# A change to a kernel

A Trainium2 kernel in Tile for eight cores. Each change is traced through the code before it is run; then its result is given, and at the end why.

## The inputs

From the reference program:

~~~python
kernel_name = 'mk_prb_d2_jaxref_r8_4bf721'
~~~

The reference program's inputs, by name, type and shape, before any split over the cores:

~~~text
L0_attn_x: bfloat16 [2, 1024, 512]
L0_attn_Wqkv: bfloat16 [512, 384]
L0_attn_bqkv: bfloat16 [384]
L0_attn_Wo: bfloat16 [128, 512]
L0_attn_bo: bfloat16 [512]
L0_ffn_W_res: bfloat16 [16, 512]
L0_ffn_W_pre: bfloat16 [4, 512]
L0_ffn_W_post: bfloat16 [4, 512]
L0_ffn_H_res_base: bfloat16 [4, 4]
L0_ffn_H_pre_base: bfloat16 [4]
L0_ffn_H_post_base: bfloat16 [4]
L0_ffn_gate: bfloat16 [1]
L0_ffn_W_branch: bfloat16 [128, 128]
L1_attn_Wq: bfloat16 [4096, 512]
L1_attn_Wk_down: bfloat16 [256, 512]
L1_attn_Wv_down: bfloat16 [256, 512]
L1_attn_Wk_up: bfloat16 [1024, 256]
L1_attn_Wv_up: bfloat16 [1024, 256]
L1_attn_Wo: bfloat16 [512, 4096]
L1_ffn_weight: bfloat16 [512, 512]
L1_ffn_lora_A: bfloat16 [8, 512, 16]
L1_ffn_lora_B: bfloat16 [8, 16, 512]
L1_ffn_gw1: bfloat16 [32, 512]
L1_ffn_gb1: bfloat16 [32]
L1_ffn_ln_gamma: bfloat16 [32]
L1_ffn_ln_beta: bfloat16 [32]
L1_ffn_gw2: bfloat16 [8, 32]
L1_ffn_gb2: bfloat16 [8]
~~~

## The kernel

This version passes the check below.

~~~python
import ml_dtypes
import numpy as np
import concourse.bass as bass
from concourse import mybir
AL = mybir.AluOpType
AF = mybir.ActivationFunctionType
X = mybir.AxisListType.X
F32 = mybir.dt.float32
F16 = mybir.dt.float16
BF = mybir.dt.bfloat16
G8 = [list(range(8))]
ALL = ("core_a", "core_b", "hbm")
OUT_GROUPS = [(0, (0, 1, 2, 3)), (0, (4, 5, 6, 7)), (1, (7, 6, 5, 4)), (1, (3, 0)), (1, (2,)), (1, (1,))]
def input_shard_spec():
    return {
        "L0_attn_x": (None, ALL, None),
        "L1_attn_Wq": (ALL, None),
        "L1_attn_Wk_up": (ALL, None),
        "L1_attn_Wv_up": (ALL, None),
        "L1_attn_Wo": (None, ALL),
    }
def kernel(tc, ins, outs):
    nc = tc.nc
    V, A, G, PE, SP = nc.vector, nc.scalar, nc.gpsimd, nc.tensor, nc.sync
    out = outs[0]
    pid = SP.partition_id()
    eye = np.eye(128, dtype=np.float32)
    c_eye = nc.inline_tensor(eye, name="c_eye")
    c_idh = nc.inline_tensor(eye.astype(np.float16), name="c_idh")
    c_idb = nc.inline_tensor(eye.astype(ml_dtypes.bfloat16), name="c_idb")
    mask = np.zeros((128, 1024), np.float32)
    mask[:, 896:] = np.triu(np.full((128, 128), -1e30, np.float32), 1)
    c_mask = nc.inline_tensor(mask.astype(ml_dtypes.bfloat16), name="c_mask")
    c_sel = nc.inline_tensor(np.repeat(np.eye(8, dtype=np.float32)[:, None, :], 128, axis=1), name="c_sel")
    with tc.tile_pool(name="w", bufs=1) as wp, tc.tile_pool(name="wk", bufs=2) as wk, \
            tc.tile_pool(name="ps", bufs=1, space=bass.MemoryType.PSUM) as ps:
        def psS(shape, dt, name):
            return ps.tile(shape, dt, name=name, tag="S", bufs=2)
        def psT(shape, dt, name):
            return ps.tile(shape, dt, name=name, tag="T", bufs=2)
        def psO(shape, dt, name):
            return ps.tile(shape, dt, name=name, tag="O", bufs=1)
        def psR(shape, dt, name):
            return ps.tile(shape, dt, name=name, tag="R", bufs=1)
        xt = wp.tile([128, 2, 512], BF, name="xt")
        idb = wp.tile([128, 128], BF, name="idb")
        idh = wp.tile([128, 128], F16, name="idh")
        w24 = wp.tile([24, 512], BF, name="w24")
        b24 = wp.tile([128, 24], BF, name="b24")
        SP.dma_start(out=xt[:, 0, :], in_=ins["L0_attn_x"][0, :, :])
        A.dma_start(out=idb[:], in_=c_idb[:, :])
        SP.dma_start(out=xt[:, 1, :], in_=ins["L0_attn_x"][1, :, :])
        A.dma_start(out=w24[0:16, :], in_=ins["L0_ffn_W_res"][:, :])
        A.dma_start(out=w24[16:20, :], in_=ins["L0_ffn_W_pre"][:, :])
        A.preload_act_table_set("natural_log_exp_and_others")
        SP.dma_start(out=w24[20:24, :], in_=ins["L0_ffn_W_post"][:, :])
        SP.dma_start(out=b24[:, 0:16], in_=ins["L0_ffn_H_res_base"][:, :].flatten().partition_broadcast(128))
        SP.dma_start(out=b24[:, 16:20], in_=ins["L0_ffn_H_pre_base"][:].partition_broadcast(128))
        SP.dma_start(out=b24[:, 20:24], in_=ins["L0_ffn_H_post_base"][:].partition_broadcast(128))
        SP.dma_start(out=idh[:], in_=c_idh[:, :])
        wqkv = wp.tile([128, 4, 384], BF, name="wqkv")
        SP.dma_start(out=wqkv[:], in_=ins["L0_attn_Wqkv"][:, :].rearrange("(c p) n -> p c n", p=128))
        bqkv = wp.tile([128, 3], BF, name="bqkv")
        SP.dma_start(out=bqkv[:], in_=ins["L0_attn_bqkv"][:].rearrange("(t p) -> p t", p=128))
        gate = wp.tile([128, 1], BF, name="gate")
        SP.dma_start(out=gate[:], in_=ins["L0_ffn_gate"][:].partition_broadcast(128))
        wbr = wp.tile([128, 128], BF, name="wbr")
        SP.dma_start(out=wbr[:], in_=ins["L0_ffn_W_branch"][:, :])
        wo0 = wp.tile([128, 512], BF, name="wo0")
        SP.dma_start(out=wo0[:], in_=ins["L0_attn_Wo"][:, :])
        bo0 = wp.tile([1, 512], BF, name="bo0")
        SP.dma_start(out=bo0[:], in_=ins["L0_attn_bo"][:].unsqueeze(0))
        ident = wp.tile([128, 128], F32, name="ident")
        SP.dma_start(out=ident[:], in_=c_eye[:, :])
        nat = wp.tile([128, 16, 512], BF, name="nat", tag="big1")
        wqn, won, wfn, wkdn, wvdn = nat[:, 0:4, :], nat[:, 4:8, :], nat[:, 8:12, :], nat[:, 12:14, :], nat[:, 14:16, :]
        SP.dma_start(out=wqn, in_=ins["L1_attn_Wq"][:, :].rearrange("(h p) n -> p h n", p=128))
        SP.dma_start(out=wkdn, in_=ins["L1_attn_Wk_down"][:, :].rearrange("(h p) n -> p h n", p=128))
        SP.dma_start(out=wvdn, in_=ins["L1_attn_Wv_down"][:, :].rearrange("(h p) n -> p h n", p=128))
        wkun = wp.tile([128, 256], BF, name="wkun")
        SP.dma_start(out=wkun[:], in_=ins["L1_attn_Wk_up"][:, :])
        wvun = wp.tile([128, 256], BF, name="wvun")
        SP.dma_start(out=wvun[:], in_=ins["L1_attn_Wv_up"][:, :])
        SP.dma_start(out=won, in_=ins["L1_attn_Wo"][:, :].rearrange("(h p) n -> p h n", p=128))
        SP.dma_start(out=wfn, in_=ins["L1_ffn_weight"][:, :].rearrange("(h p) n -> p h n", p=128))
        loA = wp.tile([128, 4, 8, 16], BF, name="loA")
        for cb in range(4):
            SP.dma_start(out=loA[:, cb, :, :], in_=ins["L1_ffn_lora_A"][:, cb * 128:(cb + 1) * 128, :].rearrange("e p r -> p e r"))
        loB = wp.tile([128, 512], BF, name="loB")
        SP.dma_start(out=loB[:], in_=ins["L1_ffn_lora_B"][:, :, :].rearrange("e r o -> (e r) o"))
        gw1n = wp.tile([32, 512], BF, name="gw1n")
        SP.dma_start(out=gw1n[:], in_=ins["L1_ffn_gw1"][:, :])
        gw2n = wp.tile([8, 32], BF, name="gw2n")
        SP.dma_start(out=gw2n[:], in_=ins["L1_ffn_gw2"][:, :])
        gv = wp.tile([128, 3, 32], BF, name="gv")
        for k, nm in enumerate(("gb1", "ln_gamma", "ln_beta")):
            SP.dma_start(out=gv[:, k, :], in_=ins["L1_ffn_" + nm][:].partition_broadcast(128))
        gb2 = wp.tile([128, 8], BF, name="gb2")
        SP.dma_start(out=gb2[:], in_=ins["L1_ffn_gb2"][:].partition_broadcast(128))
        maskb = wp.tile([128, 1024], BF, name="maskb")
        SP.dma_start(out=maskb[:], in_=c_mask[:, :])
        sel = wp.tile([128, 8], F32, name="sel")
        SP.dma_start(out=sel[:], in_=c_sel[bass.ds(pid, 1), :, :].rearrange("o p e -> (o p) e"))
        mhalf = wp.tile([128, 4], F32, name="mhalf")
        G.memset(mhalf[:], -0.5)
        EPSR = 1.1920929e-07
        epst = wp.tile([128, 2], F32, name="epst")
        G.memset(epst[:, 0:1], EPSR * 1e-5)
        G.memset(epst[:, 1:2], 1e-5)
        mone = wp.tile([128, 1], F32, name="mone")
        G.memset(mone[:], -1.0)
        oneb = wp.tile([128, 128], BF, name="oneb")
        G.memset(oneb[:], 1.0)
        def rsqrt(dst, src, tmp, scale, eps):
            A.activation(out=tmp, in_=src, func=AF.Ln, scale=scale, bias=eps)
            return A.activation(out=dst, in_=tmp, func=AF.Exp, scale=-0.5)
        Rk = [wp.tile([128, 2, 4, 5], F32, name="Rk%d" % k) for k in range(2)]
        Uk = [wp.tile([128, 2, 4, 5], F32, name="Uk%d" % k) for k in range(2)]
        Sk = [wp.tile([128, 2, 4, 5], F32, name="Sk%d" % k) for k in range(2)]
        for k in range(2):
            G.memset(Rk[k][:], 0.0)
            G.memset(Uk[k][:], 0.0)
        w24T = wp.tile([128, 4, 24], BF, name="w24T")
        ptw = psT([128, 4, 24], BF, "ptw")
        for cb in range(4):
            PE.transpose(out=ptw[:, cb, :], in_=w24[:, cb * 128:(cb + 1) * 128], identity=idb[:24, :24])
        A.copy(out=w24T[:], in_=ptw[:])
        xbT = wp.tile([128, 4, 2, 128], BF, name="xbT")
        for b in range(2):
            pt = psS([128, 4, 128], BF, "pt")
            for cb in range(4):
                PE.transpose(out=pt[:, cb, :], in_=xt[:, b, cb * 128:(cb + 1) * 128], identity=idb[:])
            A.copy(out=xbT[:, :, b, :], in_=pt[:])
        lps = psR([128, 2, 24], F32, "lps")
        lw = psO([128, 24], F32, "lw")
        for cb in range(4):
            PE.matmul(lw[:], lhsT=oneb[:], rhs=w24T[:, cb, :], start=(cb == 0), stop=(cb == 3))
        w1s = wp.tile([128, 24], F32, name="w1s")
        A.copy(out=w1s[:], in_=lw[:])
        for b in range(2):
            for cb in range(4):
                PE.matmul(lps[:, b, :], lhsT=xbT[:, cb, b, :], rhs=w24T[:, cb, :], start=(cb == 0), stop=(cb == 3))
        st0 = wp.tile([128, 2, 6], F32, name="st0")
        mv0 = wp.tile([128, 2, 2], F32, name="mv0")
        for b in range(2):
            V.bn_stats(out=st0[:, b, :], in_=xt[:, b, :])
            V.bn_aggr(out=mv0[:, b, :], in_=st0[:, b, :])
        ve0 = wp.tile([128, 2, 2], F32, name="ve0")
        rq0 = wp.tile([128, 2, 2], F32, name="rq0")
        nm0 = wp.tile([128, 2], F32, name="nm0")
        V.tensor_scalar(out=nm0[:], in0=mv0[:, :, 0], scalar1=-1.0, scalar2=None, op0=AL.mult)
        rsqrt(rq0[:, 0, :], mv0[:, :, 1], ve0[:, 0, :], 1.0 + EPSR, epst[:, 0:1])
        lc = wp.tile([128, 2, 24], F32, name="lc")
        lg = wp.tile([128, 2, 24], F32, name="lg")
        for b in range(2):
            V.scalar_tensor_tensor(out=lc[:, b, :], in0=w1s[:], scalar=nm0[:, b:b + 1], in1=lps[:, b, :], op0=AL.mult, op1=AL.add)
        for b in range(2):
            V.scalar_tensor_tensor(out=lg[:, b, :], in0=lc[:, b, :], scalar=rq0[:, 0, b:b + 1], in1=b24[:], op0=AL.mult, op1=AL.add)
        rm = wp.tile([128, 2, 4], F32, name="rm")
        V.tensor_reduce(out=rm[:], in_=lg[:, :, 0:16].rearrange("p b (i j) -> p b i j", i=4), axis=X, op=AL.max)
        Zc = wp.tile([128, 2, 4, 4], F32, name="Zc")
        V.tensor_tensor(out=Zc[:], in0=lg[:, :, 0:16].rearrange("p b (i j) -> p b i j", i=4),
                        in1=rm[:].unsqueeze(3).to_broadcast([128, 2, 4, 4]), op=AL.subtract)
        cm = wp.tile([128, 2, 4], F32, name="cm")
        V.tensor_reduce(out=cm[:], in_=Zc[:].rearrange("p b i j -> p b j i"), axis=X, op=AL.max)
        Zd = wp.tile([128, 2, 4, 4], F32, name="Zd")
        V.tensor_tensor(out=Zd[:], in0=Zc[:], in1=cm[:].unsqueeze(2).to_broadcast([128, 2, 4, 4]), op=AL.subtract)
        Zr = [wp.tile([128, 2, 4, 4], F32, name="Zr%d" % k) for k in range(2)]
        V.tensor_scalar(out=Zr[0][:], in0=Zd[:], scalar1=-6.0, scalar2=None, op0=AL.max)
        ZT = Zr[0][:].rearrange("p b i j -> p b j i")
        V.tensor_tensor(out=Zd[:, :, :, 0:3], in0=Zr[0][:, :, :, 0:3], in1=Zr[0][:, :, :, 1:4], op=AL.subtract)
        V.tensor_tensor(out=Zr[1][:, :, :, 0:3], in0=ZT[:, :, :, 0:3], in1=ZT[:, :, :, 1:4], op=AL.subtract)
        A.activation(out=Uk[0][:, :, :, 0:4], in_=cm[:].unsqueeze(2).to_broadcast([128, 2, 4, 4]), func=AF.Exp, scale=10.0)
        A.activation(out=Rk[0][:, :, :, 4], in_=Zr[0][:, :, :, 3], func=AF.Exp, scale=10.0)
        A.activation(out=Rk[0][:, :, :, 1:4], in_=Zd[:, :, :, 0:3], func=AF.Exp, scale=10.0)
        A.activation(out=Rk[1][:, :, :, 4], in_=ZT[:, :, :, 3], func=AF.Exp, scale=10.0)
        sk_ready = A.activation(out=Rk[1][:, :, :, 1:4], in_=Zr[1][:, :, :, 0:3], func=AF.Exp, scale=10.0)
        KT = wp.tile([128, 2, 4, 4], F32, name="KT")
        A.activation(out=KT[:], in_=ZT, func=AF.Exp, scale=10.0)
        gsig = wp.tile([128, 1], F32, name="gsig")
        g1 = wp.tile([128, 1], F32, name="g1")
        Pk = wp.tile([128, 2, 4, 4], F32, name="Pk")
        Pg = wp.tile([128, 2, 4, 4], F32, name="Pg")
        Sk_last = [None]
        marks = {}
        pdr = wp.tile([128, 2, 512], BF, name="pdr", tag="sh4")
        G.memset(pdr[:], 0.0)
        def half(k):
            for b in range(2):
                V.tensor_tensor_scan(out=Sk[k][:, b, :, :].rearrange("p r m -> p (r m)"), data0=Rk[k][:, b, :, :].rearrange("p r m -> p (r m)"),
                                     data1=Uk[k][:, b, :, :].rearrange("p r m -> p (r m)"), initial=0.0, op0=AL.mult, op1=AL.add)
            for b in range(2):
                Sk_last[0] = V.reciprocal(out=Uk[1 - k][:, b, :, 0:4], in_=Sk[k][:, b, :, 4].unsqueeze(1).to_broadcast([128, 4, 4]))
        with tc.issue_after(sk_ready.ins):
            rsqrt(rq0[:, 1, :], mv0[:, :, 1], ve0[:, 1, :], 1.0, epst[:, 1:2])
        with tc.high_priority():
            for it in range(50):
                half(0)
                half(1)
                marks[it] = Sk_last[0].ins
                if it in (43, 47):
                    V.tensor_copy(out=pdr[:, it // 47, 0:1], in_=Uk[0][:, 0, 0, 0:1])
        xh = wp.tile([128, 2, 512], F16, name="xh")
        nmr0 = wp.tile([128, 2], F32, name="nmr0")
        G.tensor_tensor(out=nmr0[:], in0=nm0[:], in1=rq0[:, 1, :], op=AL.mult)
        xhT = wp.tile([128, 4, 2, 128], F16, name="xhT")
        for b in range(2):
            with tc.issue_after(sk_ready.ins):
                A.activation(out=xh[:, b, :], in_=xt[:, b, :], func=AF.Identity, scale=rq0[:, 1, b:b + 1], bias=nmr0[:, b:b + 1])
            pt = psT([128, 4, 128], F16, "pt")
            for cb in range(4):
                PE.transpose(out=pt[:, cb, :], in_=xh[:, b, cb * 128:(cb + 1) * 128], identity=idh[:])
            A.copy(out=xhT[:, :, b, :], in_=pt[:])
        ge = wp.tile([128, 1], F32, name="ge")
        gneg = wp.tile([128, 1], F32, name="gneg")
        gab = wp.tile([128, 2], F32, name="gab")
        G.tensor_scalar(out=gab[:, 0:1], in0=gate[:], scalar1=0.0, scalar2=None, op0=AL.min)
        G.tensor_scalar(out=ge[:], in0=gate[:], scalar1=-1.0, scalar2=None, op0=AL.mult)
        G.tensor_scalar(out=gneg[:], in0=ge[:], scalar1=0.0, scalar2=None, op0=AL.min)
        G.tensor_tensor(out=gab[:, 1:2], in0=gab[:, 0:1], in1=gneg[:], op=AL.add)
        gex = wp.tile([128, 3], F32, name="gex")
        with tc.issue_after(sk_ready.ins):
            A.activation(out=gex[:, 0:2], in_=gab[:], func=AF.Exp)
            G.tensor_scalar(out=gex[:, 1:2], in0=gex[:, 1:2], scalar1=1.0, scalar2=None, op0=AL.add)
            A.activation(out=gex[:, 2:3], in_=gneg[:], func=AF.Exp)
            G.tensor_tensor(out=gex[:, 1:2], in0=gex[:, 1:2], in1=mone[:], op=AL.pow)
            G.tensor_tensor(out=gsig[:], in0=gex[:, 0:1], in1=gex[:, 1:2], op=AL.mult)
            G.tensor_tensor(out=g1[:], in0=gex[:, 2:3], in1=gex[:, 1:2], op=AL.mult)
            hl = lg[:, :, 16:24].rearrange("p b (k n) -> p b k n", k=2)
            hx = wp.tile([128, 2, 2], F32, name="hx")
            V.tensor_reduce(out=hx[:], in_=hl, axis=X, op=AL.max)
            hd = wp.tile([128, 2, 2, 4], F32, name="hd")
            G.tensor_tensor(out=hd[:], in0=hl, in1=hx[:].unsqueeze(3).to_broadcast([128, 2, 2, 4]), op=AL.subtract)
            he = wp.tile([128, 2, 2, 4], F32, name="he")
            A.activation(out=he[:], in_=hd[:], func=AF.Exp)
            hs = wp.tile([128, 2, 2, 2], F32, name="hs")
            G.tensor_tensor(out=hs[:], in0=he[:, :, :, 0:2], in1=he[:, :, :, 2:4], op=AL.add)
            G.tensor_tensor(out=hs[:, :, :, 0], in0=hs[:, :, :, 0], in1=hs[:, :, :, 1], op=AL.add)
            G.tensor_tensor(out=hs[:, :, :, 1], in0=hs[:, :, :, 0], in1=mone[:].unsqueeze(2).to_broadcast([128, 2, 2]), op=AL.pow)
            hp = wp.tile([128, 2, 2, 4], F32, name="hp")
            G.tensor_tensor(out=hp[:], in0=he[:], in1=hs[:, :, :, 1].unsqueeze(3).to_broadcast([128, 2, 2, 4]), op=AL.mult)
        bq = wp.tile([128, 3], F32, name="bq")
        G.tensor_copy(out=bq[:], in_=bqkv[:])
        kv = wp.tile([128, 2, 2, 128], F16, name="kv")
        q0 = wp.tile([128, 2, 128], F16, name="q0")
        for which, dst in ((0, q0[:]), (1, kv[:, 0, :, :])):
            pq = psT([128, 2, 128], F32, "pq")
            for cb in range(4):
                PE.matmul(pq[:], lhsT=wqkv[:, cb, which * 128:(which + 1) * 128], rhs=xhT[:, cb, :, :],
                          start=(cb == 0), stop=(cb == 3))
            A.activation(out=dst, in_=pq[:], func=AF.Identity, bias=bq[:, which:which + 1])
        for b in range(2):
            pq = psT([128, 128], F32, "pq")
            for cb in range(4):
                PE.matmul(pq[:], lhsT=xhT[:, cb, b, :], rhs=wqkv[:, cb, 256:384], start=(cb == 0), stop=(cb == 3))
            A.copy(out=kv[:, 1, b, :], in_=pq[:])
        kvg = wp.tile([128, 8, 2, 2, 128], F16, name="kvg", tag="big3")
        with tc.collective(replica_groups=G8, shared_outs=[kvg[:]], sems=1) as cx:
            inc = cx.remote_dma_broadcast_einops(kvg[:].rearrange("p r a b t -> p r (a b t)"),
                                                 kv[:].rearrange("p a b t -> p (a b t)"),
                                                 remote_sem=cx.sems[0], repeat="R p f -> S p R f")
            cx.wait_inc(cx.sems[0], inc, acquire=[kvg[:]])
        isq = float(1.0 / np.sqrt(128.0))
        x1p = [psR([128, 512], F32, "x1p0"), psO([128, 512], F32, "x1p1")]
        dgp = wp.tile([128, 2, 2, 4, 128], F16, name="dgp", tag="sh3")
        dgg = wp.tile([128, 128], F16, name="dgg")
        G.tensor_tensor(out=dgg[:], in0=idh[:], in1=g1[:].to_broadcast([128, 128]), op=AL.mult)
        for b in range(2):
            for k in range(2):
                G.tensor_tensor(out=dgp[:, b, k, :, :], in0=idh[:].unsqueeze(1).to_broadcast([128, 4, 128]),
                                in1=hp[:, b, k, :].unsqueeze(2).to_broadcast([128, 4, 128]), op=AL.mult)
        for b in range(2):
            PE.matmul(x1p[b][:], lhsT=idb[:], rhs=xt[:, b, :], start=True, stop=False)
            PE.matmul(x1p[b][:], lhsT=oneb[0:1, :], rhs=bo0[:], start=False, stop=False)
            PE.matmul(x1p[b][:], lhsT=dgg[:], rhs=xh[:, b, :], start=False, stop=False)
        for b in range(2):
            s0 = psS([128, 1024], F32, "S")
            for hh in range(2):
                PE.matmul(s0[:, hh * 512:(hh + 1) * 512], lhsT=q0[:, b, :], rhs=kvg[:, hh * 4:hh * 4 + 4, 0, b, :],
                          start=True, stop=True)
            nm = wk.tile([128, 1], F32, name="nm0")
            with tc.issue_after(marks[22 + 8 * b]):
                V.tensor_reduce(out=nm[:], in_=s0[:], axis=X, op=AL.max, negate=True)
            nms = wk.tile([128, 1], F32, name="nms0")
            G.tensor_scalar(out=nms[:], in0=nm[:], scalar1=isq, scalar2=None, op0=AL.mult)
            p0 = wk.tile([128, 1024], F16, name="p0")
            l0 = wk.tile([128, 1], F32, name="l0")
            A.activation(out=p0[:], in_=s0[:], func=AF.Exp, scale=isq, bias=nms[:], accum_out=l0[:])
            li = wk.tile([128, 1], F32, name="li0")
            G.tensor_tensor(out=li[:], in0=l0[:], in1=mone[:], op=AL.pow)
            dg = wk.tile([128, 128], F16, name="dg0")
            G.tensor_tensor(out=dg[:], in0=idh[:], in1=li[:].to_broadcast([128, 128]), op=AL.mult)
            o0 = psS([128, 128], F32, "o0")
            for kt in range(8):
                if kt % 4 == 0:
                    pp = psT([128, 4, 128], F32, "pp")
                PE.matmul(pp[:, kt % 4, :], lhsT=p0[:, kt * 128:(kt + 1) * 128], rhs=dg[:], start=True, stop=True)
                if kt % 4 == 3:
                    ppT = wk.tile([128, 4, 128], F16, name="ppT")
                    A.copy(out=ppT[:], in_=pp[:])
                    for k2 in range(4):
                        kk = kt - 3 + k2
                        PE.matmul(o0[:], lhsT=kvg[:, kk, 1, b, :], rhs=ppT[:, k2, :], start=(kk == 0), stop=(kk == 7))
            oT = wk.tile([128, 128], F16, name="oT0")
            A.activation(out=oT[:], in_=o0[:], func=AF.Identity, bias=bq[:, 2:3])
            PE.matmul(x1p[b][:], lhsT=oT[:], rhs=wo0[:], start=False, stop=False)
            px = psT([128, 128], F32, "px")
            for n in range(4):
                PE.matmul(px[:], lhsT=xh[:, b, n * 128:(n + 1) * 128], rhs=dgp[:, b, 0, n, :], start=(n == 0), stop=(n == 3))
            xpT = wk.tile([128, 128], F16, name="xpT")
            A.copy(out=xpT[:], in_=px[:])
            py = psT([128, 128], F32, "px")
            PE.matmul(py[:], lhsT=xpT[:], rhs=wbr[:], start=True, stop=True)
            yb = wk.tile([128, 128], F16, name="yb")
            A.copy(out=yb[:], in_=py[:])
            for n in range(4):
                PE.matmul(x1p[b][:, n * 128:(n + 1) * 128], lhsT=dgp[:, b, 1, n, :], rhs=yb[:], start=False, stop=False)
        wqT = wp.tile([128, 4, 4, 128], BF, name="wqT")
        woT = wp.tile([128, 4, 512], BF, name="woT")
        wdT = wp.tile([128, 4, 8, 2, 32], BF, name="wdT")
        wkuT = wp.tile([128, 2, 128], BF, name="wkuT")
        wvuT = wp.tile([128, 2, 128], BF, name="wvuT")
        wfT = wp.tile([128, 4, 512], BF, name="wfT")
        gw1T = wp.tile([128, 4, 32], F32, name="gw1T")
        gw2T = wp.tile([32, 8], F32, name="gw2T")
        def tr4(name):
            return psT([128, 4, 128], BF, "ptw")
        for kv_, src in ((0, wkdn), (1, wvdn)):
            for r in range(2):
                p4 = tr4("d")
                for cb in range(4):
                    PE.transpose(out=p4[:, cb, :], in_=src[:, r, cb * 128:(cb + 1) * 128], identity=idb[:])
                A.copy(out=wdT[:, :, 4 * r:4 * r + 4, kv_, :], in_=p4[:].rearrange("p c (h l) -> p c h l", h=4))
        for h in range(4):
            p4 = tr4("q")
            for cb in range(4):
                PE.transpose(out=p4[:, cb, :], in_=wqn[:, h, cb * 128:(cb + 1) * 128], identity=idb[:])
            A.copy(out=wqT[:, :, h, :], in_=p4[:])
        p4 = tr4("u")
        for jj in range(2):
            PE.transpose(out=p4[:, jj, :], in_=wkun[:, jj * 128:(jj + 1) * 128], identity=idb[:])
            PE.transpose(out=p4[:, 2 + jj, :], in_=wvun[:, jj * 128:(jj + 1) * 128], identity=idb[:])
        A.copy(out=wkuT[:], in_=p4[:, 0:2, :])
        A.copy(out=wvuT[:], in_=p4[:, 2:4, :])
        for ob in range(4):
            p4 = tr4("f")
            for cb in range(4):
                PE.transpose(out=p4[:, cb, :], in_=wfn[:, ob, cb * 128:(cb + 1) * 128], identity=idb[:])
            A.copy(out=wfT[:, :, ob * 128:(ob + 1) * 128], in_=p4[:])
        for ob in range(4):
            p4 = tr4("o")
            for h in range(4):
                PE.transpose(out=p4[:, h, :], in_=won[:, ob, h * 128:(h + 1) * 128], identity=idb[:])
            A.copy(out=woT[:, :, ob * 128:(ob + 1) * 128], in_=p4[:])
        p4 = psT([128, 4, 32], BF, "ptw")
        for cb in range(4):
            PE.transpose(out=p4[:, cb, :], in_=gw1n[:, cb * 128:(cb + 1) * 128], identity=idb[:32, :32])
        A.copy(out=gw1T[:], in_=p4[:])
        p4 = psT([32, 8], BF, "ptw")
        PE.transpose(out=p4[:], in_=gw2n[:], identity=idb[:8, :8])
        A.copy(out=gw2T[:], in_=p4[:])
        for b in range(2):
            V.scalar_tensor_tensor(out=Pk[:, b, :, :], in0=KT[:, b, :, :], scalar=gsig[:], in1=Uk[1][:, b, :, 0:4], op0=AL.mult, op1=AL.mult)
        for b in range(2):
            V.tensor_tensor(out=Pg[:, b, :, :], in0=Pk[:, b, :, :], in1=Uk[0][:, b, 0, 0:4].unsqueeze(2).to_broadcast([128, 4, 4]), op=AL.mult)
        x1 = wp.tile([128, 2, 512], F32, name="x1", tag="sh2")
        dgr = wp.tile([128, 2, 4, 4, 128], F16, name="dgr", tag="big2")
        st = wp.tile([128, 2, 6], F32, name="ln1_st")
        mv = wp.tile([128, 2, 2], F32, name="ln1_mv")
        rs = wp.tile([128, 2], F32, name="ln1_rs")
        ve = wp.tile([128, 2], F32, name="ln1_ve")
        x16 = wp.tile([128, 2, 512], F16, name="x16")
        xn32 = wp.tile([128, 2, 512], F32, name="xn32", tag="sh0")
        xnT16 = [wp.tile([128, 4, 128], F16, name="xnT16%d" % b) for b in range(2)]
        xnT32 = wp.tile([128, 2, 4, 128], F32, name="xnT32", tag="sh1")
        xg = [wp.tile([128, 8, 4, 128], F16, name="xg%d" % b) for b in range(2)]
        latS = [wp.tile([128, 16, 4, 8], F16, name="latS%d" % b) for b in range(2)]
        LT = [wp.tile([128, 128, 4, 8], F16, name="LT%d" % b, tag="big%d" % (3 + b)) for b in range(2)]
        cnt = wp.tile([128, 16], F32, name="cnt")
        cntg = wp.tile([128, 8, 16], F32, name="cntg")
        dgs = wp.tile([128, 2, 128], F16, name="dgs")
        nmn = wp.tile([128, 2], F32, name="nmn")
        QT = wp.tile([128, 4, 2, 1024], F16, name="QT", tag="big1")
        def project_q(b, hf, h):
            pq = psT([128, 512], F32, "pp")
            for cb in range(4):
                PE.matmul(pq[:], lhsT=wqT[:, cb, h, :], rhs=xg[b][:, hf * 4:hf * 4 + 4, cb, :], start=(cb == 0), stop=(cb == 3))
            A.activation(out=QT[:, h, b, hf * 512:(hf + 1) * 512], in_=pq[:], func=AF.Copy, scale=isq)
        kvt = {}
        def kv_tiles():
            KVt = wp.tile([128, 2, 2, 1024], F16, name="KVt", tag="big2")
            kvt["k"] = KVt[:, 0, :, :]
            kvt["v"] = KVt[:, 1, :, :].rearrange("p b (h d) -> p b h d", h=8)
        def project_k(b, hf):
            pk = psT([128, 512], F32, "pp")
            for jj in range(2):
                last = PE.matmul(pk[:], lhsT=wkuT[:, jj, :], rhs=LT[b][:, :, jj, hf * 4:hf * 4 + 4].rearrange("p a h -> p h a"),
                          start=(jj == 0), stop=(jj == 1))
            V.tensor_copy(out=kvt["k"][:, b, hf * 512:(hf + 1) * 512], in_=pk[:])
            return last
        def project_v(b, hf):
            pv = psT([128, 4, 128], F32, "pp")
            for h4 in range(4):
                for jj in range(2):
                    last = PE.matmul(pv[:, h4, :], lhsT=LT[b][:, :, 2 + jj, hf * 4 + h4], rhs=wvuT[:, jj, :], start=(jj == 0), stop=(jj == 1))
            V.tensor_copy(out=kvt["v"][:, b, hf * 4:hf * 4 + 4, :], in_=pv[:])
            return last
        pd = psS([128, 512], F32, "pd")
        for k in range(2):
            for _ in range((12, 8)[k]):
                PE.matmul(pd[:], lhsT=idb[:], rhs=pdr[:, k, :], start=True, stop=True)
        with tc.collective(replica_groups=G8, shared_outs=[xg[0][:], xg[1][:], LT[0][:], LT[1][:], cntg[:]], sems=5) as cx:
            def gather(k, dst, src, tile_):
                inc = cx.remote_dma_broadcast_einops(dst, src, remote_sem=cx.sems[k], repeat="R p f -> S p R f")
                cx.wait_inc(cx.sems[k], inc, acquire=[tile_])
            for b in range(2):
                for i in range(4):
                    for j in range(4):
                        k = i * 4 + j
                        if k % 4 == 2 or (k == 1 and b == 0):
                            A.activation(out=dgr[:, b, i, j, :], in_=idh[:], func=AF.Copy, scale=Pg[:, b, j, i:i + 1])
                        elif k % 4 == 1:
                            G.tensor_tensor(out=dgr[:, b, i, j, :], in0=idh[:], in1=Pg[:, b, j, i:i + 1].to_broadcast([128, 128]), op=AL.mult)
                        else:
                            V.tensor_scalar(out=dgr[:, b, i, j, :], in0=idh[:], scalar1=Pg[:, b, j, i:i + 1], scalar2=None, op0=AL.mult)
                for i in range(4):
                    for j in range(4):
                        PE.matmul(x1p[b][:, i * 128:(i + 1) * 128], lhsT=dgr[:, b, i, j, :], rhs=xh[:, b, j * 128:(j + 1) * 128],
                                  start=False, stop=(i == 3 and j == 3))
                V.bn_stats(out=st[:, b, :], in_=x1p[b][:])
                V.bn_aggr(out=mv[:, b, :], in_=st[:, b, :])
                rs_last = rsqrt(rs[:, b:b + 1], mv[:, b, 1:2], ve[:, b:b + 1], 1.0, epst[:, 1:2])
                V.tensor_scalar(out=nmn[:, b:b + 1], in0=mv[:, b, 0:1], scalar1=-1.0, scalar2=None, op0=AL.mult)
                A.activation(out=x16[:, b, :], in_=x1p[b][:], func=AF.Identity, bias=nmn[:, b:b + 1])
                V.tensor_scalar(out=dgs[:, b, :], in0=idh[:], scalar1=rs[:, b:b + 1], scalar2=None, op0=AL.mult)
            def normT(b):
                pt = psT([128, 4, 128], F32, "pt")
                for cb in range(4):
                    PE.matmul(pt[:, cb, :], lhsT=x16[:, b, cb * 128:(cb + 1) * 128], rhs=dgs[:, b, :], start=True, stop=True)
                A.copy(out=xnT16[b][:], in_=pt[:])
                gather(b, xg[b][:].rearrange("p r c t -> p r (c t)"), xnT16[b][:].rearrange("p c t -> p (c t)"), xg[b][:])
            def latents(b):
                pl = psS([128, 8, 16, 4], F32, "pl")
                xv = xnT16[b][:].rearrange("p c (x jj jp) -> p c jp x jj", jj=4, jp=2)
                for hk in range(8):
                    for jp in range(2):
                        for cb in range(4):
                            PE.matmul(pl[64 * jp:64 * jp + 64, hk, :, :], lhsT=wdT[:, cb, hk, :, :].rearrange("p k l -> p (k l)"),
                                      rhs=xv[:, cb, jp, :, :], start=(cb == 0), stop=(cb == 3))
                A.copy(out=latS[b][:].rearrange("p x j h -> p h x j"), in_=pl[:])
                gather(2 + b, LT[b][:].rearrange("p (r x) j h -> p r (x j h)", r=8), latS[b][:].rearrange("p x j h -> p (x j h)"), LT[b][:])
            normT(0)
            latents(0)
            normT(1)
            for b in range(2):
                with tc.issue_after(rs_last.ins):
                    A.copy(out=x1[:, b, :], in_=x1p[b][:])
                V.tensor_scalar(out=xn32[:, b, :], in0=x1[:, b, :], scalar1=mv[:, b, 0:1], scalar2=rs[:, b:b + 1],
                                op0=AL.subtract, op1=AL.mult)
                pt = psT([128, 4, 128], F32, "pt")
                for cb in range(4):
                    PE.transpose(out=pt[:, cb, :], in_=xn32[:, b, cb * 128:(cb + 1) * 128], identity=ident[:])
                A.copy(out=xnT32[:, b, :, :], in_=pt[:])
            with tc.high_priority():
                oh = wp.tile([128, 2, 2, 8], F32, name="oh")
                tg = wp.tile([128, 2, 2], F32, name="tg")
                ph = psR([128, 2, 32], F32, "ph")
                for b in range(2):
                    for cb in range(4):
                        PE.matmul(ph[:, b, :], lhsT=xnT32[:, b, cb, :], rhs=gw1T[:, cb, :], start=(cb == 0), stop=(cb == 3))
                hh = wp.tile([128, 2, 32], F32, name="hh")
                V.tensor_tensor(out=hh[:], in0=ph[:], in1=gv[:, 0, :].unsqueeze(1).to_broadcast([128, 2, 32]), op=AL.add)
                hst = wp.tile([128, 2, 6], F32, name="hst")
                hmv = wp.tile([128, 2, 2], F32, name="hmv")
                hrs = wp.tile([128, 2], F32, name="hrs")
                for b in range(2):
                    V.bn_stats(out=hst[:, b, :], in_=hh[:, b, :])
                    V.bn_aggr(out=hmv[:, b, :], in_=hst[:, b, :])
                hve = wp.tile([128, 2], F32, name="hve")
                rsqrt(hrs[:], hmv[:, :, 1], hve[:], 1.0, epst[:, 1:2])
                for b in range(2):
                    V.tensor_scalar(out=hh[:, b, :], in0=hh[:, b, :], scalar1=hmv[:, b, 0:1], scalar2=hrs[:, b:b + 1], op0=AL.subtract, op1=AL.mult)
                V.tensor_tensor(out=hh[:], in0=hh[:], in1=gv[:, 1, :].unsqueeze(1).to_broadcast([128, 2, 32]), op=AL.mult)
                V.tensor_tensor(out=hh[:], in0=hh[:], in1=gv[:, 2, :].unsqueeze(1).to_broadcast([128, 2, 32]), op=AL.add)
                V.tensor_scalar(out=hh[:], in0=hh[:], scalar1=0.0, scalar2=None, op0=AL.max)
            for h in range(4):
                project_q(0, 0, h)
            latents(1)
            kv_tiles()
            k_last = project_k(0, 0)
            v_last = project_v(0, 0)
            with tc.high_priority():
                phT = psR([32, 2, 128], F32, "ph")
                for b in range(2):
                    with tc.issue_after(k_last.ins):
                        PE.transpose(out=phT[:, b, :], in_=hh[:, b, :], identity=ident[:])
                hT = wp.tile([32, 2, 128], F32, name="hT")
                V.tensor_copy(out=hT[:], in_=phT[:])
                pg = psR([128, 2, 8], F32, "ph")
                for b in range(2):
                    with tc.issue_after(v_last.ins):
                        PE.matmul(pg[:, b, :], lhsT=hT[:, b, :], rhs=gw2T[:], start=True, stop=True)
                gt = wp.tile([128, 2, 8], F32, name="gt")
                V.tensor_tensor(out=gt[:], in0=pg[:], in1=gb2[:].unsqueeze(1).to_broadcast([128, 2, 8]), op=AL.add)
                m8 = wp.tile([128, 2, 8], F32, name="m8")
                for b in range(2):
                    V.max(out=m8[:, b, :], in_=gt[:, b, :])
                for b in range(2):
                    V.tensor_tensor(out=oh[:, b, :, :], in0=gt[:, b, :].unsqueeze(1).to_broadcast([128, 2, 8]),
                                    in1=m8[:, b, 0:2].unsqueeze(2).to_broadcast([128, 2, 8]), op=AL.is_equal)
                dm = wp.tile([128, 2], F32, name="dm")
                V.tensor_tensor(out=dm[:], in0=m8[:, :, 1], in1=m8[:, :, 0], op=AL.subtract)
                ed = wp.tile([128, 2], F32, name="ed")
                A.activation(out=ed[:], in_=dm[:], func=AF.Exp)
                V.tensor_scalar(out=dm[:], in0=ed[:], scalar1=1.0, scalar2=None, op0=AL.add)
                V.reciprocal(out=tg[:, :, 0], in_=dm[:])
                V.tensor_tensor(out=tg[:, :, 1], in0=tg[:, :, 0], in1=ed[:], op=AL.mult)
                ones = wp.tile([128, 128], F32, name="ones")
                G.memset(ones[:], 1.0)
                pc = psR([128, 16], F32, "ph")
                for b in range(2):
                    PE.matmul(pc[:], lhsT=ones[:], rhs=oh[:, b, :, :].rearrange("p k e -> p (k e)"), start=(b == 0), stop=(b == 1))
                V.tensor_copy(out=cnt[:], in_=pc[:])
                gather(4, cntg[:], cnt[:], cntg[:])
        call = wp.tile([128, 16], F32, name="call")
        V.tensor_reduce(out=call[:], in_=cntg[:].rearrange("p r e -> p e r"), axis=X, op=AL.add)
        V.tensor_scalar(out=call[:], in0=call[:], scalar1=768.0, scalar2=0.0625, op0=AL.is_le, op1=AL.mult)
        resid = wp.tile([128, 2, 512], F32, name="resid")
        def ffn(b):
            wk0 = wk.tile([128, 2, 8], F32, name="wk0")
            for k in range(2):
                V.scalar_tensor_tensor(out=wk0[:, k, :], in0=oh[:, b, k, :], scalar=tg[:, b, k:k + 1],
                                       in1=call[:, k * 8:(k + 1) * 8], op0=AL.mult, op1=AL.mult)
            we = wk.tile([128, 8], F32, name="we")
            V.tensor_tensor(out=we[:], in0=wk0[:, 0, :], in1=wk0[:, 1, :], op=AL.add)
            pa = psR([128, 8, 16], F32, "pa")
            for cb in range(4):
                PE.matmul(pa[:], lhsT=xnT16[b][:, cb, :], rhs=loA[:, cb, :, :], start=(cb == 0), stop=(cb == 3))
            tm = wk.tile([128, 8, 16], F16, name="tm")
            V.tensor_tensor(out=tm[:], in0=pa[:], in1=we[:].unsqueeze(2).to_broadcast([128, 8, 16]), op=AL.mult)
            ptm = psR([128, 128], F16, "pa")
            PE.transpose(out=ptm[:], in_=tm[:].rearrange("p e r -> p (e r)"), identity=idh[:])
            tmT = wk.tile([128, 128], F16, name="tmT")
            A.copy(out=tmT[:], in_=ptm[:])
            pf = psR([128, 512], F32, "pa")
            for cb in range(4):
                PE.matmul(pf[:], lhsT=xnT16[b][:, cb, :], rhs=wfT[:, cb, :], start=(cb == 0), stop=False)
            PE.matmul(pf[:], lhsT=tmT[:], rhs=loB[:], start=False, stop=True)
            V.tensor_tensor(out=resid[:, b, :], in0=pf[:], in1=x1[:, b, :], op=AL.add)
        def units(b, hf):
            return [lambda h=h: project_q(b, hf, h) for h in range(4)] + [lambda: project_k(b, hf), lambda: project_v(b, hf)]
        TILES = [(g, gi, b, t) for g, (b, tiles) in enumerate(OUT_GROUPS) for gi, t in enumerate(tiles)]
        NT = len(TILES)
        state = {"ev": 0}
        parts = {}
        Ps, invs = {}, {}
        def score_units(k):
            g, gi, b, t = TILES[k]
            n = (t + 1) * 128
            P = Ps[k] = wk.tile([128, 4, n], F16, name="P", tag="Pq" if k in (13, 15) else "P")
            nmx = wk.tile([128, 4], F32, name="nmx")
            ls = wk.tile([128, 4], F32, name="ls")
            inv = invs[k] = wk.tile([128, 4], F16, name="inv", bufs=4)
            hstep = 1 if n > 512 else 2
            def unit(h0):
                s = psS([128, 1024], F32, "S")
                for hx_ in range(hstep):
                    h = h0 + hx_
                    o = hx_ * 512
                    for c0 in range(0, n, 512):
                        c1 = min(n, c0 + 512)
                        PE.matmul(s[:, o + c0:o + c1], lhsT=QT[:, h, b, t * 128:(t + 1) * 128], rhs=kvt["k"][:, b, c0:c1], start=True, stop=True)
                for hx_ in range(hstep):
                    h = h0 + hx_
                    o = hx_ * 512
                    sm = wk.tile([128, 1024], F32, name="sm", bufs=3)
                    V.tensor_tensor_reduce(out=sm[:, 0:n], in0=s[:, o:o + n], in1=maskb[:, 1024 - n:1024], scale=-1.0, scalar=3.0e38,
                                           op0=AL.add, op1=AL.min, accum_out=nmx[:, h:h + 1])
                    A.activation(out=P[:, h, :], in_=sm[:, 0:n], func=AF.Exp, bias=nmx[:, h:h + 1], scale=-1.0, accum_out=ls[:, h:h + 1])
                if h0 + hstep == 4:
                    with nc.allow_low_precision("softmax weights"):
                        V.reciprocal(out=inv[:], in_=ls[:])
            return [lambda h0=h0: unit(h0) for h0 in range(0, 4, hstep)]
        def value_units(k):
            g, gi, b, t = TILES[k]
            P, inv = Ps.pop(k), invs.pop(k)
            po = {}
            PTs = {}
            chunks = [list(range(c, min(c + 2, t + 1))) for c in range(0, t + 1, 2)]
            def trans(c):
                kts = chunks[c]
                pp = psT([128, 2, 512], F16, "pp")
                for j, kt in enumerate(kts):
                    for h in range(4):
                        PE.transpose(out=pp[:, j, h * 128:(h + 1) * 128], in_=P[:, h, kt * 128:(kt + 1) * 128], identity=idh[:])
                PT = PTs[c] = wk.tile([128, 2, 512], F16, name="PT", bufs=3)
                state["ev"] += 1
                m = len(kts)
                if state["ev"] % 3 == 0:
                    A.copy(out=PT[:, 0:m, :], in_=pp[:, 0:m, :])
                else:
                    V.tensor_copy(out=PT[:, 0:m, :], in_=pp[:, 0:m, :])
            def av(c):
                if c == 0:
                    po[0] = psS([128, 512], F32, "po") if k in (13, 15) else psO([128, 512], F32, "po")
                for j, kt in enumerate(chunks[c]):
                    PE.matmul(po[0][:], lhsT=kvt["v"][:, b, kt, :], rhs=PTs[c][:, j, :], start=(kt == 0), stop=(kt == t))
            invB = {}
            def inverse():
                pb = psT([128, 512], F32, "pp") if k < 4 else psS([128, 512], F32, "pb") if k >= 12 else psR([128, 512], F32, "pa")
                for h in range(4):
                    PE.matmul(pb[:, h * 128:(h + 1) * 128], lhsT=inv[:, h:h + 1].to_broadcast([128, 128]), rhs=idh[:], start=True, stop=True)
                invB[0] = wk.tile([128, 512], F32, name="invB")
                A.copy(out=invB[0][:], in_=pb[:])
            OT = {}
            def norm():
                OT[0] = wk.tile([128, 4, 128], F16, name="OT", bufs=5)
                V.tensor_tensor(out=OT[0][:].rearrange("p h q -> p (h q)"), in0=po[0][:], in1=invB[0][:], op=AL.mult)
            def oproj():
                if gi == 0:
                    parts[g] = wp.tile([128, len(OUT_GROUPS[g][1]), 512], BF, name="part%d" % g, tag=("sh0", "sh1", "sh2", "sh3", "part4", "part5")[g])
                pr = psR([128, 512], F32, "pa")
                for h in range(4):
                    PE.matmul(pr[:], lhsT=OT[0][:, h, :], rhs=woT[:, h, :], start=(h == 0), stop=(h == 3))
                V.scalar_tensor_tensor(out=parts[g][:, gi, :], in0=resid[:, b, :], scalar=sel[:, t:t + 1], in1=pr[:],
                                       op0=AL.mult, op1=AL.add)
                if gi == len(OUT_GROUPS[g][1]) - 1:
                    emit(g)
            nchunk = len(chunks)
            us = []
            for c in range(nchunk + 1):
                if c < nchunk:
                    us.append(lambda c=c: trans(c))
                if c == min(1, nchunk - 1):
                    us.append(inverse)
                if c >= 1:
                    us.append(lambda c=c: av(c - 1))
            us.append(norm)
            return us, oproj
        def exchange(cx, g, s0, s1, ro, fin):
            b, tiles = OUT_GROUPS[g]
            inc = cx.remote_dma_broadcast_einops(ro[:].rearrange("p g n -> p (g n)"), parts[g][:].rearrange("p g n -> p (g n)"), remote_sem=cx.sems[s0],
                                                 reduce="R (S h) n -> S h n", op=AL.add)
            cx.wait_inc(cx.sems[s0], inc, acquire=[ro[:]])
            inc = cx.remote_dma_broadcast_einops(fin[:].rearrange("p g n -> p (g n)"), ro[:].rearrange("p g n -> p (g n)"), remote_sem=cx.sems[s1],
                                                 repeat="R h n -> S (R h) n")
            cx.wait_inc(cx.sems[s1], inc, acquire=[fin[:]])
            for gi, t in enumerate(tiles):
                (SP if gi % 2 == 0 or g < 3 else A).dma_start(out=out[b, t * 128:(t + 1) * 128, :], in_=fin[:, gi, :])
        def emit(g):
            ng = len(OUT_GROUPS[g][1])
            if g < 3:
                ro = wk.tile([16, ng, 512], BF, name="ro", bufs=1)
                fin = wk.tile([128, ng, 512], BF, name="fin", tag="fin", bufs=1)
            else:
                ro = wk.tile([16, ng, 512], BF, name="ro%d" % g, bufs=1)
                fin = wk.tile([128, ng, 512], BF, name="fin%d" % g, bufs=1)
            with tc.collective(replica_groups=G8, shared_ins=[parts[g][:]], shared_outs=[ro[:], fin[:]], sems=2) as cx:
                exchange(cx, g, 0, 1, ro, fin)
        def merge(a, b):
            res = []
            na, nb = len(a), len(b)
            j = 0
            for i, u in enumerate(a):
                res.append(u)
                while j < nb and (j + 1) * na <= (i + 1) * nb:
                    res.append(b[j])
                    j += 1
            return res + b[j:]
        fill = units(0, 1) + units(1, 1) + units(1, 0)
        for u in score_units(0):
            u()
        late = []
        ahead = {k: [k + 1] for k in range(11)}
        ahead[11], ahead[12] = [12, 13], [14, 15]
        for k in range(NT):
            us, oproj = value_units(k)
            nl = 0 if k < 4 else min(len(late), 2)
            seq = us[:2] + [late.pop(0) for _ in range(nl)] + us[2:]
            su = [u for k2 in ahead.get(k, ()) for u in score_units(k2)]
            fl = [fill.pop(0) for _ in range((2, 2, 2, 3, 3, 3, 3)[k] if k < 7 else 0)]
            seq = merge(seq, su)
            for q, u in enumerate(fl):
                seq.insert(min(3 * q, len(seq)), u)
            for u in seq:
                u()
            if k == 2:
                ffn(0)
                ffn(1)
            late.append(oproj)
        for u in late:
            u()
~~~

## The check

Each version is built for the chip and then run in the instruction-level simulator with its race detector on. The run must end, and the outputs must be finite and agree with the reference within bounds. A version can fail by a data race, a semaphore race, a deadlock, NaN or inf, wrong values, a read of memory that it has not written, or a refusal by the build. The simulator fills memory that was never written with NaN and refuses most reads of bytes that still belong to an earlier tile. Tile gives a tile its slot at its first write; tiles of one tag take their slots in the order in which the code first writes them, while other ready work may be reordered; a deadlock over slots is found when the kernel is built.

## Change 1, to the kernel above

~~~diff
--- before.py
+++ after.py
@@ -1,3 +1,4 @@
+import contextlib
 import ml_dtypes
 import numpy as np
 import concourse.bass as bass
@@ -10,7 +11,7 @@
 BF = mybir.dt.bfloat16
 G8 = [list(range(8))]
 ALL = ("core_a", "core_b", "hbm")
-OUT_GROUPS = [(0, (0, 1, 2, 3)), (0, (4, 5, 6, 7)), (1, (7, 6, 5, 4)), (1, (3, 0)), (1, (2,)), (1, (1,))]
+OUT_GROUPS = [(0, (0, 1, 2, 3)), (0, (4, 5, 6, 7)), (1, (7, 6, 5, 4)), (1, (3, 0)), (1, (2, 1))]
 def input_shard_spec():
     return {
         "L0_attn_x": (None, ALL, None),
@@ -51,8 +52,8 @@
         A.dma_start(out=idb[:], in_=c_idb[:, :])
         SP.dma_start(out=xt[:, 1, :], in_=ins["L0_attn_x"][1, :, :])
         A.dma_start(out=w24[0:16, :], in_=ins["L0_ffn_W_res"][:, :])
-        A.dma_start(out=w24[16:20, :], in_=ins["L0_ffn_W_pre"][:, :])
         A.preload_act_table_set("natural_log_exp_and_others")
+        SP.dma_start(out=w24[16:20, :], in_=ins["L0_ffn_W_pre"][:, :])
         SP.dma_start(out=w24[20:24, :], in_=ins["L0_ffn_W_post"][:, :])
         SP.dma_start(out=b24[:, 0:16], in_=ins["L0_ffn_H_res_base"][:, :].flatten().partition_broadcast(128))
         SP.dma_start(out=b24[:, 16:20], in_=ins["L0_ffn_H_pre_base"][:].partition_broadcast(128))
@@ -124,7 +125,7 @@
         ptw = psT([128, 4, 24], BF, "ptw")
         for cb in range(4):
             PE.transpose(out=ptw[:, cb, :], in_=w24[:, cb * 128:(cb + 1) * 128], identity=idb[:24, :24])
-        A.copy(out=w24T[:], in_=ptw[:])
+        V.tensor_copy(out=w24T[:], in_=ptw[:])
         xbT = wp.tile([128, 4, 2, 128], BF, name="xbT")
         for b in range(2):
             pt = psS([128, 4, 128], BF, "pt")
@@ -279,8 +280,14 @@
                 PE.matmul(s0[:, hh * 512:(hh + 1) * 512], lhsT=q0[:, b, :], rhs=kvg[:, hh * 4:hh * 4 + 4, 0, b, :],
                           start=True, stop=True)
             nm = wk.tile([128, 1], F32, name="nm0")
+            sb = wk.tile([128, 1024], BF, name="sb0", bufs=1, tag="sm")
+            A.copy(out=sb[:], in_=s0[:])
+            mx = wk.tile([128, 512], BF, name="mx0", bufs=1)
             with tc.issue_after(marks[22 + 8 * b]):
-                V.tensor_reduce(out=nm[:], in_=s0[:], axis=X, op=AL.max, negate=True)
+                V.tensor_tensor(out=mx[:], in0=sb[:, 0:512], in1=sb[:, 512:1024], op=AL.max)
+                V.tensor_tensor(out=mx[:, 0:256], in0=mx[:, 0:256], in1=mx[:, 256:512], op=AL.max)
+                V.tensor_tensor(out=mx[:, 0:128], in0=mx[:, 0:128], in1=mx[:, 128:256], op=AL.max)
+                V.tensor_reduce(out=nm[:], in_=mx[:, 0:128], axis=X, op=AL.max, negate=True)
             nms = wk.tile([128, 1], F32, name="nms0")
             G.tensor_scalar(out=nms[:], in0=nm[:], scalar1=isq, scalar2=None, op0=AL.mult)
             p0 = wk.tile([128, 1024], F16, name="p0")
@@ -413,6 +420,13 @@
             def gather(k, dst, src, tile_):
                 inc = cx.remote_dma_broadcast_einops(dst, src, remote_sem=cx.sems[k], repeat="R p f -> S p R f")
                 cx.wait_inc(cx.sems[k], inc, acquire=[tile_])
+            def normT(b):
+                pt = psT([128, 4, 128], F32, "pt")
+                for cb in range(4):
+                    PE.matmul(pt[:, cb, :], lhsT=x16[:, b, cb * 128:(cb + 1) * 128], rhs=dgs[:, b, :], start=True, stop=True)
+                evac = A.copy(out=xnT16[b][:], in_=pt[:])
+                gather(b, xg[b][:].rearrange("p r c t -> p r (c t)"), xnT16[b][:].rearrange("p c t -> p (c t)"), xg[b][:])
+                return evac
             for b in range(2):
                 for i in range(4):
                     for j in range(4):
@@ -429,27 +443,23 @@
                                   start=False, stop=(i == 3 and j == 3))
                 V.bn_stats(out=st[:, b, :], in_=x1p[b][:])
                 V.bn_aggr(out=mv[:, b, :], in_=st[:, b, :])
-                rs_last = rsqrt(rs[:, b:b + 1], mv[:, b, 1:2], ve[:, b:b + 1], 1.0, epst[:, 1:2])
-                V.tensor_scalar(out=nmn[:, b:b + 1], in0=mv[:, b, 0:1], scalar1=-1.0, scalar2=None, op0=AL.mult)
-                A.activation(out=x16[:, b, :], in_=x1p[b][:], func=AF.Identity, bias=nmn[:, b:b + 1])
+                with tc.issue_after(evac0.ins) if b == 1 else contextlib.nullcontext():
+                    rs_last = rsqrt(rs[:, b:b + 1], mv[:, b, 1:2], ve[:, b:b + 1], 1.0, epst[:, 1:2])
+                    V.tensor_scalar(out=nmn[:, b:b + 1], in0=mv[:, b, 0:1], scalar1=-1.0, scalar2=None, op0=AL.mult)
+                    A.activation(out=x16[:, b, :], in_=x1p[b][:], func=AF.Identity, bias=nmn[:, b:b + 1])
                 V.tensor_scalar(out=dgs[:, b, :], in0=idh[:], scalar1=rs[:, b:b + 1], scalar2=None, op0=AL.mult)
-            def normT(b):
-                pt = psT([128, 4, 128], F32, "pt")
-                for cb in range(4):
-                    PE.matmul(pt[:, cb, :], lhsT=x16[:, b, cb * 128:(cb + 1) * 128], rhs=dgs[:, b, :], start=True, stop=True)
-                A.copy(out=xnT16[b][:], in_=pt[:])
-                gather(b, xg[b][:].rearrange("p r c t -> p r (c t)"), xnT16[b][:].rearrange("p c t -> p (c t)"), xg[b][:])
+                if b == 0:
+                    evac0 = normT(0)
             def latents(b):
                 pl = psS([128, 8, 16, 4], F32, "pl")
                 xv = xnT16[b][:].rearrange("p c (x jj jp) -> p c jp x jj", jj=4, jp=2)
                 for hk in range(8):
-                    for jp in range(2):
-                        for cb in range(4):
+                    for cb in range(4):
+                        for jp in range(2):
                             PE.matmul(pl[64 * jp:64 * jp + 64, hk, :, :], lhsT=wdT[:, cb, hk, :, :].rearrange("p k l -> p (k l)"),
                                       rhs=xv[:, cb, jp, :, :], start=(cb == 0), stop=(cb == 3))
                 A.copy(out=latS[b][:].rearrange("p x j h -> p h x j"), in_=pl[:])
                 gather(2 + b, LT[b][:].rearrange("p (r x) j h -> p r (x j h)", r=8), latS[b][:].rearrange("p x j h -> p (x j h)"), LT[b][:])
-            normT(0)
             latents(0)
             normT(1)
             for b in range(2):
@@ -526,6 +536,8 @@
         V.tensor_reduce(out=call[:], in_=cntg[:].rearrange("p r e -> p e r"), axis=X, op=AL.add)
         V.tensor_scalar(out=call[:], in0=call[:], scalar1=768.0, scalar2=0.0625, op0=AL.is_le, op1=AL.mult)
         resid = wp.tile([128, 2, 512], F32, name="resid")
+        resid16 = wp.tile([128, 512], F16, name="resid16")
+        dsel = wp.tile([128, 2, 128], F16, name="dsel")
         def ffn(b):
             wk0 = wk.tile([128, 2, 8], F32, name="wk0")
             for k in range(2):
@@ -547,6 +559,11 @@
                 PE.matmul(pf[:], lhsT=xnT16[b][:, cb, :], rhs=wfT[:, cb, :], start=(cb == 0), stop=False)
             PE.matmul(pf[:], lhsT=tmT[:], rhs=loB[:], start=False, stop=True)
             V.tensor_tensor(out=resid[:, b, :], in0=pf[:], in1=x1[:, b, :], op=AL.add)
+            if b == 1:
+                G.tensor_copy(out=resid16[:], in_=resid[:, 1, :])
+                for k in (14, 15):
+                    t = TILES[k][3]
+                    G.tensor_tensor(out=dsel[:, k - 14, :], in0=idh[:], in1=sel[:, t:t + 1].to_broadcast([128, 128]), op=AL.mult)
         def units(b, hf):
             return [lambda h=h: project_q(b, hf, h) for h in range(4)] + [lambda: project_k(b, hf), lambda: project_v(b, hf)]
         TILES = [(g, gi, b, t) for g, (b, tiles) in enumerate(OUT_GROUPS) for gi, t in enumerate(tiles)]
@@ -618,12 +635,18 @@
                 V.tensor_tensor(out=OT[0][:].rearrange("p h q -> p (h q)"), in0=po[0][:], in1=invB[0][:], op=AL.mult)
             def oproj():
                 if gi == 0:
-                    parts[g] = wp.tile([128, len(OUT_GROUPS[g][1]), 512], BF, name="part%d" % g, tag=("sh0", "sh1", "sh2", "sh3", "part4", "part5")[g])
+                    parts[g] = wp.tile([128, len(OUT_GROUPS[g][1]), 512], BF, name="part%d" % g, tag=("sh0", "sh1", "sh2", "sh3", "part4")[g])
                 pr = psR([128, 512], F32, "pa")
+                if k >= 14:
+                    PE.matmul(pr[:], lhsT=dsel[:, k - 14, :], rhs=resid16[:], start=True, stop=False)
                 for h in range(4):
-                    PE.matmul(pr[:], lhsT=OT[0][:, h, :], rhs=woT[:, h, :], start=(h == 0), stop=(h == 3))
-                V.scalar_tensor_tensor(out=parts[g][:, gi, :], in0=resid[:, b, :], scalar=sel[:, t:t + 1], in1=pr[:],
-                                       op0=AL.mult, op1=AL.add)
+                    PE.matmul(pr[:], lhsT=OT[0][:, h, :], rhs=woT[:, h, :], start=(h == 0 and k < 14), stop=(h == 3))
+                if k < 14:
+                    V.scalar_tensor_tensor(out=parts[g][:, gi, :], in0=resid[:, b, :], scalar=sel[:, t:t + 1], in1=pr[:],
+                                           op0=AL.mult, op1=AL.add)
+                else:
+                    A.copy(out=parts[g][:, gi, 0:320], in_=pr[:, 0:320])
+                    V.tensor_copy(out=parts[g][:, gi, 320:512], in_=pr[:, 320:512])
                 if gi == len(OUT_GROUPS[g][1]) - 1:
                     emit(g)
             nchunk = len(chunks)
~~~

### Trace

**1. The hunks in order.**
- `import contextlib`.
- `OUT_GROUPS`: groups (2,) and (1,) merge into `(1, (2, 1))`, so there are five groups.
- The `w24[16:20]` load moves from the A queue to SP.
- `w24T` is evacuated by V.
- Layer-0 maximum: new `sb0` (tag "sm", `bufs=1`) and new `mx0`.
- `normT` moves up and returns `evac`; `normT(0)` now runs inside the b loop, and b=1's rsqrt block sits in `issue_after(evac0.ins)`.
- `latents`: the cb and jp loops swap.
- New `resid16` and `dsel`, written in `ffn(1)`.
- `oproj`: for k >= 14 the residual enters by matmul, with a split evacuation.

**2. Group indices.** TILES has 4+4+4+2+2 = 16 entries. k=12 is t=3, k=13 is t=0, k=14 is (g=4, gi=0, t=2) and k=15 is (g=4, gi=1, t=1). The tag tuple has five entries for g 0..4. At k=15, `gi == len(...)-1` holds, so `emit(4)` follows both part writes. `fin4` is [128,2,512] and `ro4` is [16,2,512]; 128 = 8·16 rows suits the reduction. `k in (13, 15)` still names t=0 and t=1. `gi % 2` sends one output to SP and one to A, at distinct rows. Nothing is lost.

**3. w24 and w24T.** Rows 16:20 still have exactly one writer before the transposes. V reads `ptw`, BF in PSUM, which the Trainium skill's PSUM page allows for any dtype at an element-aligned start. The output is SBUF.

**4. sb0 and mx0.** `A.copy(out=sb[:], in_=s0[:])` reads all 1024 columns that two matmuls wrote. The tree runs 512, 256, 128: `mx[:, 0:512]` is written first, then 0:256 from 0:256 and 256:512, then 0:128. Output and in0 coincide exactly in place, and `tensor_tensor` has no 2-port mode, so nothing is overtaken. The reduce reads 0:128, all written, and outputs F32.

Does a BF-rounded maximum change the answer? `nms` is only the shift; `l0` accumulates with the same shift, so it cancels. The shift error is at most about 1/256 of the maximum score, far from F16 overflow for ordinary scores.

**5. Slots of "sm".** Can the slot deadlock? b=0's sb is read by V after `marks[22]`, and b=1's sb waits for that read. The Sinkhorn half-steps on V depend only on Rk, Uk and Sk, not on the later A copy. The later `sm` tiles come after both `sb` tiles in code order. No cycle arises with one slot or with three. Whether one tag may be declared with `bufs=1` here and `bufs=3` later, and which count holds, is not in the printed lines.

**6. Space.** The layout is tight, so it is added up in bytes per partition, rounded to 32.

Pool w in the passing code:
- loads up to `ident`: 9600
- `big1`: 16384
- `wkun` to `sel`: 6464
- memset constants and Rk/Uk/Sk: 1312
- `w24T` to `Pg`: 3936
- `sh4`, `xh`, `xhT` and small tiles: 6560
- `bq`, `kv`, `q0`: 1568
- `big3`: 8192
- `sh3` and `dgg`: 4352
- transposed weights: 17952
- `x1`, `big2`, statistics, `x16`: 14496
- `sh0`, `xnT16`, `sh1`: 10240
- `xg`, `latS`, `big4`: 26624
- `cnt` to `nmn`: 1120
- gating and `ones`: 2304
- `call`, `resid`, parts 4 and 5: 6208

That is 137312.

Pool wk:
- layer 0: 8448
- ffn: 1216
- P and Pq: 20480
- `nmx`, `ls`, `inv`: 256
- `sm`: 12288
- PT, invB, OT: 15360
- ro and fin: 16384

That is 74432. Together they give 211744.

The Trainium skill's SBUF page gives about 208 KiB usable, 212992 bytes. The change adds `mx0` 1024, `resid16` 1024 and `dsel` 512; the merged part, ro and fin keep their sizes. With three "sm" slots the total is 214304, which is 1312 above that approximate figure. With one slot it is 206112, which fits. The exact limit is not printed either, so this stays open as the main risk.

**7. normT moved.** `evac0` is bound at the end of trip b=0, before trip b=1 evaluates `issue_after(evac0.ins)`; the conditional does not touch it at b=0. `normT(0)` reads `x16[:,0]` and `dgs[:,0]`, both written just before. Is there a cycle? `evac0` depends only on b=0 statistics and its matmuls; the held A instructions of b=1 feed nothing of b=0. V instructions in the block are on another engine and get no edge. `rs_last` still ends as b=1's activation. The gathers keep semaphores 0, 2, 1, 3, 4, one each, so no wait can be met by another's increment.

**8. latents.** `pl` is one bank of 512 fp32 columns. For hk=0 the order is cb=0 jp=0 start, cb=0 jp=1 start, then cb=1 jp=0, and so on. Does the second start clear the first group's bits? jp=0 writes partitions 0..63 and jp=1 writes 64..127. By the Trainium skill's PSUM page, the cleared region is the bank times the written quadrants, so the two groups stay independent. At hk=1 a start clears bits of finished hk=0 columns, whose data remains. At hk=7 it is the same. The outputs are different column tiles of one row tile, which may share a bank.

**9. Residual by matmul.** `dsel` is diag(sel[:,t]) in F16, and `resid16` is the F16 copy of `resid[:,1]`. The product is sel·resid, as the old `scalar_tensor_tensor` gave; k=14 and k=15 are both b=1. `start=True` is on the dsel matmul, h=0 then has `start=False`, and stop is at h=3. For k < 14 the old flags hold. G reads and writes SBUF only. `ffn(1)` runs after k=2, long before oproj 14, and TILES exists by then.

**10. Split evacuation.** A takes columns 0:320 and V takes 320:512 of one `pr` bank. ACT and DVE on one bank × quadrant would collide if unordered, but `pr` is a single tile and Tile serializes two engines on the same bank. Together the copies write all 512 columns before `emit`.

**11. Weighing.** The data flow, PSUM flags, semaphores and engine operands close. The riskiest new access is the `sb0` slot under tag "sm": its order is closed by V's first max, which releases it, but its buffer count bears on the space sum. The overflow rests on an approximate limit and on an unseen choice of slots, so a refusal by the build is possible rather than shown. The forecast is a pass, with refusal for space or for the tag's mismatched `bufs` as the main alternative.

Verdict before the run: it passes the check (chance of passing: 60 in 100).

### Result

The version was refused by the build.

~~~text
AssertionError: In a pool, same tags must have the same bufs, align_bytes and offset, but bufs 3 != 1 or align_bytes 32 != 32 or offset None != None for sm
~~~

## Trying a fix

Step 5 left this question open, and the build answers it: one tag of a pool has one `bufs`. The change's `sb0` registers tag "sm" in `wk` with `bufs=1`; the passing code's `sm` in `score_units` then asks for 3, hence `bufs 3 != 1`. The 32 and None pairs agree. `sb0` must declare 3, because shrinking `sm` would alter the score pipeline. Three slots raise step 6's sum to 214304, above its approximate 212992, so the additions need existing slots. `mx0` fits an "sm" slot. `resid16` and `dsel` take 1536 bytes and fit the 2048 of "sh4", whose `pdr` is last read by the `pd` matmuls. No other printed tag mixes counts.

~~~diff
--- before.py
+++ after.py
@@ -281,7 +281,7 @@
                           start=True, stop=True)
             nm = wk.tile([128, 1], F32, name="nm0")
-            sb = wk.tile([128, 1024], BF, name="sb0", bufs=1, tag="sm")
+            sb = wk.tile([128, 1024], BF, name="sb0", bufs=3, tag="sm")
             A.copy(out=sb[:], in_=s0[:])
-            mx = wk.tile([128, 512], BF, name="mx0", bufs=1)
+            mx = wk.tile([128, 512], BF, name="mx0", bufs=3, tag="sm")
             with tc.issue_after(marks[22 + 8 * b]):
                 V.tensor_tensor(out=mx[:], in0=sb[:, 0:512], in1=sb[:, 512:1024], op=AL.max)
@@ -537,6 +537,7 @@
         V.tensor_scalar(out=call[:], in0=call[:], scalar1=768.0, scalar2=0.0625, op0=AL.is_le, op1=AL.mult)
         resid = wp.tile([128, 2, 512], F32, name="resid")
-        resid16 = wp.tile([128, 512], F16, name="resid16")
-        dsel = wp.tile([128, 2, 128], F16, name="dsel")
+        rdsel = wp.tile([128, 768], F16, name="rdsel", tag="sh4")
+        resid16 = rdsel[:, 0:512]
+        dsel = rdsel[:, 512:768].rearrange("p (k q) -> p k q", k=2)
         def ffn(b):
             wk0 = wk.tile([128, 2, 8], F32, name="wk0")
~~~

Every "sm" tile now declares 3, so the assertion closes. The sum returns to 211744, the passing kernel's own. The second `mx0` takes a slot that V's first maximum on the first `sb0` frees, and `rdsel` waits for matmuls issued well before `ffn(1)`, so neither wait closes a cycle. The remaining risk is a fault that the early refusal hid, such as the interleaved groups in `latents` or the moved `normT(0)`. A pass is likely. Chance of passing: 83 in 100.

The patched version passed the check.

The run confirms that equal counts cure the refusal; the patched version was not run on a chip. "`sb0` must declare 3" is false: a tag of its own, with `bufs=1`, would also meet the assertion, for 2048 more bytes, though no run tested whether that fits. "so the additions need existing slots" is unproven: the limit is approximate, and no run tested `bufs=3` alone. The second `mx0` waits for a slot with "sm" shared, as it would with one slot of its own.

## Why change 1 failed

A tag within one pool is a single set of slots, and every tile that asks for it has to state the same slot count, alignment and offset. The build's own assertion says so. In this kernel a tile without `tag=` takes its name as tag, so the `sm` of `score_units` belongs to the set that the change joined. Before the change the tiles named `sm` were the only users of that tag, all created by one line, so no second count could meet theirs.

On a chip. The build refuses this version, so no program exists and nothing reaches a chip.

The trace in hindsight. Step 5 reached the place and passed over it. It said that whether one tag may have `bufs=1` and later `bufs=3` "and which count holds, is not in the printed lines". The rule was indeed not printed, but both requests were, and two counts for one set of slots should have weighed as a likely refusal.

The passing kernel's habits pointed the same way: every repeated tag there keeps one count, with `psS` and `psT` fixing `bufs=2`, and `psO` and `psR` fixing `bufs=1`.

Step 6 then worked out a total for one slot and for three, as though the builder would pick one, and step 11 ranked a pass above the refusal. Its sums are not what stopped the build. Whether the 1312 bytes above the approximate limit would have been refused stays unknown, since the patched version brings the sum back to the passing kernel's. Step 5's finding of no cycle for either count settles nothing about this fault.

To carry over. When a change gives a tile an existing tag in the same pool, find every other tile of that tag, including those that have it by default name, and compare `bufs`, `align_bytes` and offset; any difference is refused at build.
